# A change to a kernel

A Trainium2 kernel in raw Bass. Each change is traced through the code before it is run; then its result is given, and at the end why.

## The inputs

From the reference program:

~~~python
kernel_name = 'mk_seq_preln_d1_jaxref_r8_8ba3ef'
~~~

The reference program's inputs, by name, type and shape:

~~~text
L0_attn_x: float32 [4, 1024, 128]
L0_attn_Wq: float32 [128, 128]
L0_attn_bq: float32 [128]
L0_attn_Wk: float32 [128, 128]
L0_attn_bk: float32 [128]
L0_attn_Wv: float32 [128, 128]
L0_attn_bv: float32 [128]
L0_attn_Wo: float32 [128, 128]
L0_attn_bo: float32 [128]
L0_ffn_Wg: float32 [128, 8]
L0_ffn_Ws1: float32 [128, 256]
L0_ffn_Ws3: float32 [128, 256]
L0_ffn_Ws2: float32 [256, 128]
L0_ffn_We1: float32 [8, 128, 256]
L0_ffn_We3: float32 [8, 128, 256]
L0_ffn_We2: float32 [8, 256, 128]
~~~

## The kernel

This version passes the check below. Parts that the changes do not touch are left out, as marked.

~~~python
from contextlib import ExitStack
import concourse.bass as bass
from concourse import mybir
F32 = mybir.dt.float32
F32R = mybir.dt.float32r
BF16 = mybir.dt.bfloat16
U32 = mybir.dt.uint32
I32 = mybir.dt.int32
ACT = mybir.ActivationFunctionType
ALU = mybir.AluOpType
AX = mybir.AxisListType.X
P = 128
D = 128
B, S = 4, 1024
H, DH = 16, 8
GH = 4
# ... lines 17 to 23 stand in the diff
SC = 4
FF = 256
NE = 8
UNITS = NE + 1
# ... lines 28 to 31 left out
ROW = D + NE
MASKED = -1.0e30
SCALE = float(DH) ** -0.5
PIECES = ([(0, j, HALF - P * j) for j in range(4)] + [(1, j, HALF) for j in range(4)]
          + [(1, 4 + j, HALF - P * j) for j in range(4)])
NPIECE = len(PIECES)
PAIRS = 2 * NPIECE
HEADS = GH * NPIECE
SLOTS_P = 6
# ... lines 41 to 82 stand in the diff
    x_tiles = x.rearrange("b (n p) d -> p (b n) d", p=P)
    out_tiles = out.rearrange("b (n p) d -> p (b n) d", p=P)
    with ExitStack() as ctx:
        def sb(name, shape, dt=F32, where=ctx):
            return where.enter_context(nc.sbuf_tensor(name, shape, dt))
        ident = sb("ident", [P, P])
# ... lines 89 to 92 left out
        neg_half = sb("neg_half", [P, TB])
        w13_hi = sb("w13_hi", [P, UNITS, 2 * FF], F32R)
        w13_lo = sb("w13_lo", [P, UNITS, 2 * FF], F32R)
        w2 = sb("w2", [P, UNITS, 2, D])
        with ExitStack() as attn:
# ... lines 98 to 109 stand in the diff
        feed_forward(nc, keep, heads_out, inverse, out_tiles)
def prepare(nc, keep, x_tiles, Wq, bq, Wk, bk, Wv, bv, Wo, bo, Wg, q_parts, k_parts):
    ident, x_all = keep["ident"], keep["x_all"]
    semaphores = []
    with ExitStack() as ctx:
        def sb(name, shape, dt=F32):
            return ctx.enter_context(nc.sbuf_tensor(name, shape, dt))
        def pair(name, shape, dt=F32):
            return [sb(f"{name}{s}", shape, dt) for s in range(2)]
        def sem(name):
            semaphores.append(nc.alloc_semaphore(name))
            return semaphores[-1]
        def sems(name):
            return [sem(f"{name}{s}") for s in range(2)]
        w_raw = sb("w_raw", [P, 4, D])
# ... lines 125 to 130 stand in the diff
        rstd = sb("rstd", [P, T])
        xn = pair("xn", [P, SC, D])
        xh = pair("xh", [P, SC * P], F32R)
        xl = pair("xl", [P, SC * P], F32R)
        qf, kf = pair("qf", [P, HALF]), pair("kf", [P, HALF])
        qh, kh = pair("qh", [P, HALF], F32R), pair("kh", [P, HALF], F32R)
        ql, kl = pair("ql", [P, HALF], F32R), pair("kl", [P, HALF], F32R)
# ... lines 138 to 152 stand in the diff
            sp.dma_start(x_all[:, 0:TB, :], x_tiles[:, 0:TB, :]).then_inc(x_in, 16)
            for n, w in enumerate((Wq, Wk, Wv, Wo)):
                sp.dma_start(w_raw[:, n, :], w).then_inc(w_in, 16)
            for n, b in enumerate((bq, bk)):
                sp.dma_start(bias_cols[:, n:n + 1], b.rearrange("(p a) -> p a", a=1)).then_inc(b_in, 16)
            for n, b in enumerate((bv, bo)):
# ... lines 159 to 161 left out
            for b in range(1, B):
                sp.dma_start(x_all[:, TB * b:TB * b + TB, :], x_tiles[:, TB * b:TB * b + TB, :]).then_inc(x_in, 16)
                sp.wait_ge(x_in, 16 * (b + 1))
            for s in range(2):
                sp.sem_inc(stored[s], STORED)
            with sp.Fori(0, B) as b:
                for s in range(2):
                    cols = slice(HALF * s, HALF * s + HALF)
                    qd = q_parts[bass.ds(b, 1), :, :, cols].rearrange("b h r c -> (b h) r c")
# ... lines 171 to 173 left out
                    sp.dma_start(qd[:, DH:2 * DH, :], qh[s][:].bitcast(F32)).then_inc(stored[s], 16)
                    sp.wait_ge(kh_done[s], b + 1)
                    sp.sem_inc(passed_sync, 1)
                    sp.dma_start(kd[:, 0:DH, :], kh[s][:].bitcast(F32)).then_inc(stored[s], 16)
                    sp.wait_ge(ql_done[s], b + 2)
                    sp.sem_inc(passed_sync, 1)
                    sp.dma_start(qd[:, 0:DH, :], ql[s][:].bitcast(F32)).then_inc(stored[s], 16)
                    sp.wait_ge(kl_done[s], b + 2)
                    sp.sem_inc(passed_sync, 1)
                    sp.dma_start(kd[:, DH:2 * DH, :], kl[s][:].bitcast(F32)).then_inc(stored[s], 16)
            for s in range(2):
# ... lines 185 to 218 stand in the diff
                nc.gpsimd.tensor_scalar(var_eps[:, t], mean_var[:, t, 1], EPS, 0.0, ALU.add, ALU.add).then_inc(eps_done, 1)
                pool.wait_ge(eps_done, c + 1)
                nc.gpsimd.tensor_tensor(rstd[:, t], var_eps[:, t], keep["neg_half"][:, 0:SC], ALU.pow).then_inc(rstd_done, 1)
            def low_parts(c):
                b, s = divmod(c, 2)
                pool.wait_ge(stored[s], STORED * b + STORED)
                for full, high, low, h_done, l_done in ((qf, qh, ql, qh_done, ql_done), (kf, kh, kl, kh_done, kl_done)):
                    pool.wait_ge(h_done[s], b + 1)
                    nc.gpsimd.tensor_tensor(low[s][:], full[s][:], high[s][:].bitcast(F32), ALU.subtract).then_inc(l_done[s], 1)
# ... lines 228 to 230 left out
            for c in range(2 * B + 2):
                if c < 2 * B:
                    root(c)
                    fill(c)
# ... lines 235 to 237 left out
        def _(dve):
# ... lines 239 to 247 left out
            def normalise(c):
                b, s = divmod(c, 2)
                dve.wait_ge(rstd_done, c + 1)
                dve.wait_ge(xT_done[s], b + 1)
                for t in range(SC):
                    n = SC * c + t
                    ins = nc.vector.tensor_scalar(xn[s][:, t, :], x_all[:, n, :], mean_var[:, n, 0:1], rstd[:, n:n + 1], ALU.subtract, ALU.mult)
                ins.then_inc(xn_done[s], 1)
            def low_part(c):
                b, s = divmod(c, 2)
                dve.wait_ge(xh_done[s], b + 1)
                nc.vector.tensor_tensor(xl[s][:], ps[:, s, :], xh[s][:].bitcast(F32), ALU.subtract).then_inc(xl_done[s], 1)
            def keep_values(c):
                b, s = divmod(c, 2)
                dve.wait_ge(v_done[s], b + 2)
                src = ps[:, 6 + s, :].rearrange("p (j g c) -> p j g c", j=SC, g=GB)
                bias = keep["row_consts"][:, 0:1, :].rearrange("p a (g c) -> p a g c", g=GB).to_broadcast([P, SC, GB, GH * DH])
                dst = keep["v_all"][:, GB * b:GB * b + GB, SC * s:SC * s + SC, :].rearrange("p g j c -> p j g c")
                nc.vector.tensor_tensor(dst, src, bias, ALU.add).then_inc(v_out[s], 1)
# ... lines 267 to 270 left out
            for c in range(2 * B + 2):
                if c < 2 * B:
                    normalise(c)
                if c == 0:
                    dve.wait_ge(w_hi_done, 2)
                    nc.vector.tensor_tensor(w_lo[:], w_psum[:, 0:3, :], w_hi[:].bitcast(F32), ALU.subtract).then_inc(w_ready, 1)
                if c == 2:
                    dve.wait_ge(b_in, 16 * 5)
                if c > 1:
                    keep_values(c - 2)
                if c + 1 < 2 * B:
# ... lines 282 to 287 stand in the diff
            act.wait_ge(wT_done, 1)
            nc.scalar.activation(w_hi[:], w_psum[:, 0:3, :], ACT.Copy).then_inc(w_hi_done, 1)
            nc.scalar.activation(keep["woT"][:], w_psum[:, 3, :], ACT.Copy).then_inc(w_hi_done, 1)
            act.wait_ge(b_in, 16 * 5)
# ... lines 292 to 295 left out
            def q_and_k(b, s):
                for full, high, f_done, h_done, mm_done, l_done, col in (
# ... lines 298 to 303 left out
                    act.wait_ge(stored[s], STORED * b + STORED)
# ... lines 305 to 311 left out
            for s in range(2):
                act.sem_inc(qf_done[s], 1)
                act.sem_inc(kf_done[s], 1)
            high_part(0, 0)
# ... lines 316 to 321 stand in the diff
            pe.wait_ge(ident_ready, 1)
            for n in range(4):
                ins = nc.tensor.transpose(ps[:, 7, D * n:D * n + D], w_raw[:, n, :], ident[:])
            ins.then_inc(wT_done, 1)
            def transpose_rows(b, s):
                pe.wait_ge(xn_done[s], b + 1)
                pe.wait_ge(xl_done[s], b + 1)
                for t in range(SC):
                    ins = nc.tensor.transpose(ps[:, s, P * t:P * t + P], xn[s][:, t, :], ident[:])
                ins.then_inc(xT_done[s], 1)
            def project(b, s):
# ... lines 333 to 340 left out
                for t in range(SC):
                    o, c = ps[:, 6 + s, P * t:P * t + P], slice(P * t, P * t + P)
# ... lines 343 to 356 left out
            pe.wait_ge(w_ready, 1)
            with pe.Fori(0, B - 1) as b:
                batch(b, True)
            batch(B - 1, False)
# ... lines 361 to 367 stand in the diff
        def sb(name, shape, dt=F32):
            return ctx.enter_context(nc.sbuf_tensor(name, shape, dt))
        def sem(name):
            return ctx.enter_context(nc.semaphore(name))
        def sems(name, n):
            return [sem(f"{name}{s}") for s in range(n)]
# ... lines 374 to 435 stand in the diff
                    for half in range(2):
                        sp.wait_ge(heads_free[half], 16 * GH * n)
                    for b in range(B - 1):
                        sp.dma_start(sums[:, b, :], sums_of(heads_out, b)).then_inc(sums_in, 16)
                if n == NG - 1:
# ... lines 441 to 444 left out
                if n + 1 < NG:
                    put_max(n + 1)
            store_heads(NG - 1, 1)
            for half in range(2):
                sp.wait_ge(heads_free[half], 16 * GH * NG)
            sp.wait_ge(sums_in, 16 * 2 * (B - 1))
# ... lines 451 to 475 stand in the diff
                nc.gpsimd.tensor_tensor(rows, rows, keep["row_consts"][:, 1:2, :].to_broadcast([P, TB, D]), ALU.add).then_inc(bias_added, 1)
            for u in range(UNITS):
                pool.wait_ge(ffw_hi, u + 1)
                nc.gpsimd.tensor_tensor(keep["w13_lo"][:, u, :], raw_up(u), keep["w13_hi"][:, u, :].bitcast(F32), ALU.subtract).then_inc(ffw_lo, 1)
            split_max(0)
            for n in range(NG):
                for c in range(NPIECE):
                    if c in DIAGONAL:
# ... lines 484 to 490 stand in the diff
            def exp_head(n, c, h):
                i = HEADS * n + GH * c + h
                if h == 0 and NPIECE * n + c >= SLOTS_P:
                    act.wait_ge(values_done, NPIECE * n + c - SLOTS_P + 1)
                w = PIECES[c][2]
# ... lines 496 to 498 left out
            def copy_out(n, half):
                act.wait_ge(values_done, NPIECE * n + (NPIECE if half else 4))
                if n > 0:
                    act.wait_ge(heads_free[half], 16 * GH * n)
                nc.scalar.activation(heads[:, half, :], ps_out[:], ACT.Copy).then_inc(copied_out, 1)
            load_keys(act, 0)
            for u in range(UNITS):
                for n, w in enumerate((We1[u], We3[u]) if u < NE else (Ws1, Ws3)):
# ... lines 507 to 514 left out
            for n in range(NG):
                for c in range(NPIECE):
                    for h in range(GH):
                        exp_head(n, c, h)
                    if c == LATE_AT and n > 0:
                        copy_out(n - 1, 1)
                    if c == HALF_AT:
                        copy_out(n, 0)
            copy_out(NG - 1, 1)
# ... lines 524 to 616 stand in the diff
                    pe.wait_ge(v_ready, n + 1)
                if c in (0, 4) and 2 * n + half > 0:
                    pe.wait_ge(copied_out, 2 * n + half)
                if c in DIAGONAL:
                    pe.wait_ge(mask_done, len(DIAGONAL) * n + DIAGONAL[c] + 1)
# ... lines 622 to 644 stand in the diff
                        for late in VALUES_LATE:
                            values(n - 1, late)
                    for early in VALUES_AT.get(c, ()):
                        values(n, early)
            for late in VALUES_LATE:
                values(NG - 1, late)
def feed_forward(nc, keep, heads_out, inverse, out_tiles):
    x_rows = nc.dram_tensor("x_rows", (B * S + 1, ROW), F32).ap()
    y_rows = nc.dram_tensor("y_rows", (SLOTS * P, D), F32).ap()
    with ExitStack() as ctx:
        def sb(name, shape, dt=F32):
            return ctx.enter_context(nc.sbuf_tensor(name, shape, dt))
        gathers = [ctx.enter_context(nc.semaphore(f"gathered{i}")) for i in range(4)]
        ff = dict(
            row_gathers=gathers[:2], output_gathers=gathers[2:],
            x_hi=sb("x_hi_all", [P, B, S], F32R),
            x_lo=sb("x_lo_all", [P, B, S], F32R),
            position=sb("position", [P, TOP, T], U32),
            place=sb("place", [P, NE, T]),
# ... lines 664 to 674 left out
def sums_of(heads_out, b):
    return heads_out[H * b:H * b + H, DH:DH + 1, :].rearrange("h a (q c) -> h (a q) c", c=P)
def inverse_of(inverse, b):
    return inverse[H * b:H * b + H, :].rearrange("h (q c) -> (h q) c", c=P)
def route(nc, keep, ff, heads_out, inverse, x_rows):
    ident, x_all = keep["ident"], keep["x_all"]
    with ExitStack() as ctx:
        def sb(name, shape, dt=F32):
            return ctx.enter_context(nc.sbuf_tensor(name, shape, dt))
        def pair(name, shape, dt=F32):
            return [sb(f"{name}{s}", shape, dt) for s in range(2)]
        def sem(name):
            return ctx.enter_context(nc.semaphore(name))
        def sems(name):
            return [sem(f"{name}{s}") for s in range(2)]
        o_raw = pair("o_raw", [P, HALF])
        over_sums = pair("over_sums", [P, HALF])
        last_sums = sb("last_sums", [P, P])
        oT = pair("oT", [P, HALF])
# ... lines 694 to 697 left out
        xn = pair("xn2", [P, SC, D])
        xT = pair("xT2", [P, HALF])
# ... lines 700 to 723 left out
        before = sb("before", [P, NE, NE])
        base, end = sb("base", [P, NE]), sb("end", [P, NE])
# ... lines 726 to 733 left out
        ps = ctx.enter_context(nc.psum_tensor("ps_route", [P, 8, 512], F32))
        o_in, o_done, y_done, x1_done = sems("o_in"), sems("o_done"), sems("y_done"), sems("x1_done")
        stats_step, mv_done, eps_done, rstd_done = sem("stats_step2"), sem("mv_done2"), sem("eps_done2"), sem("rstd_done2")
        xn_done, xT_done, xT_out, logit_done, gate_exp = sems("xn_done2"), sems("xT_done2"), sems("xT_out2"), sems("logit_done"), sems("gate_exp")
        sums_in, sums_done = sem("sums_in"), sem("sums_done")
        xh_done, xl_done, xn_free = sems("xh_done2"), sems("xl_done2"), sems("xn_free2")
        const_step, chain, row_zero, rows_out, weights_done = sem("const_step"), sem("chain"), sem("row_zero"), sem("rows_out2"), sem("weights_done")
        member_done, counted, counts_out, scanned = sem("member_done"), sem("counted"), sem("counts_out"), sem("scanned")
        block = ctx.enter_context(nc.Block())
        CONSTS = 16
        @block.sync
        def _(sp):
            def load_heads(c):
                b, s = divmod(c, 2)
                rows, cols = slice(H * b, H * b + H), slice(HALF * s, HALF * s + HALF)
                sp.wait_ge(o_done[s], b + 1)
                sp.dma_start(o_raw[s][:], heads_out[rows, 0:DH, cols]).then_inc(o_in[s], 16)
                sp.dma_start(over_sums[s][:], inverse[rows, cols].rearrange("h (a c) -> h a c", a=1).to_broadcast([H, DH, HALF])).then_inc(o_in[s], 16)
            def store_rows(c):
                b, s = divmod(c, 2)
                sp.wait_ge(xn_done[s], b + 1)
                sp.dma_start(x_rows[S * b + HALF * s:S * b + HALF * s + HALF, 0:D].rearrange("(t p) d -> p t d", p=P), xn[s][:]).then_inc(xn_free[s], 16)
# ... lines 756 to 763 left out
            sp.dma_start(x_rows[B * S:B * S + 1, :], zero_row[:]).then_inc(rows_out, 16)
# ... lines 765 to 771 left out
            sp.dma_start(x_rows[0:B * S, D:ROW].rearrange("(t p) e -> p t e", p=P), weights[:]).then_inc(rows_out, 16)
            sp.wait_ge(rows_out, 32)
# ... lines 774 to 776 left out
        def _(pool):
# ... lines 778 to 780 left out
            for m, pattern, p_step in ((descending, [[-1, NE]], 0), (numbers, [[1, NE]], 0), (tile_counts, [[P, T]], 0),
                                       (run_tokens, [[0, NE], [P, T]], 0), (slot_numbers, [[1, SLOTS + BATCH]], 0),
                                       (ff["iota"], [[1, P]], 0), (ff["slot_index"], [[P, SLOTS + BATCH]], 1)):
                nc.gpsimd.iota(m[:], pattern=pattern, base=NE if m is descending else 0, channel_multiplier=p_step,
                               allow_small_or_imprecise_dtypes=True).then_inc(const_step, 1)
            pool.wait_ge(const_step, 11)
            nc.gpsimd.affine_select(out=upper[:], in_=upper[:], compare_op=ALU.is_ge, fill=0.0, base=0,
                                    pattern=[[1, P]], channel_multiplier=-1).then_inc(const_step, 1)
            nc.gpsimd.affine_select(out=earlier[:], in_=earlier[:], compare_op=ALU.is_gt, fill=0.0, base=0,
                                    pattern=[[1, NE], [-1, NE]], channel_multiplier=0).then_inc(const_step, 1)
            nc.gpsimd.affine_select(out=same_expert[:], in_=same_expert[:], compare_op=ALU.is_gt, fill=0.0, base=0,
                                    pattern=[[1, P]], channel_multiplier=-1).then_inc(const_step, 1)
            pool.wait_ge(const_step, 14)
            nc.gpsimd.affine_select(out=same_expert[:], in_=same_expert[:], compare_op=ALU.is_ge, fill=0.0, base=0,
                                    pattern=[[-T, P // T], [0, T]], channel_multiplier=1).then_inc(const_step, 1)
            nc.gpsimd.tensor_copy(starts[:, 1, :], run_tokens[:].rearrange("p e t -> p (e t)")).then_inc(const_step, 1)
            for c in range(2 * B):
                pool.wait_ge(mv_done, c + 1)
                nc.gpsimd.tensor_scalar(var_eps[:, SC * c:SC * c + SC], mean_var[:, SC * c:SC * c + SC, 1], EPS, 0.0, ALU.add, ALU.add).then_inc(eps_done, 1)
                pool.wait_ge(eps_done, c + 1)
                nc.gpsimd.tensor_tensor(rstd[:, SC * c:SC * c + SC], var_eps[:, SC * c:SC * c + SC], keep["neg_half"][:, 0:SC], ALU.pow).then_inc(rstd_done, 1)
        @block.vector
        def _(dve):
            def tokens_of(c):
                return x_all[:, SC * c:SC * c + SC, :]
            def divide(c):
# ... lines 807 to 809 left out
                nc.vector.tensor_tensor(oT[s][:], o_raw[s][:], over_sums[s][:], ALU.mult).then_inc(o_done[s], 1)
            def statistics(c):
                b, s = divmod(c, 2)
                dve.wait_ge(y_done[s], b + 2)
                nc.vector.tensor_tensor(tokens_of(c), ps[:, s, :].rearrange("p (t d) -> p t d", t=SC), tokens_of(c), ALU.add).then_inc(x1_done[s], 1)
# ... lines 815 to 821 left out
            def normalise(c):
                b, s = divmod(c, 2)
                dve.wait_ge(rstd_done, c + 1)
# ... lines 825 to 830 left out
            def low_part(c):
                b, s = divmod(c, 2)
                dve.wait_ge(xT_out[s], b + 1)
                nc.vector.tensor_tensor(ff["x_lo"][:, b, HALF * s:HALF * s + HALF], ps[:, 2 + s, :],
                                        ff["x_hi"][:, b, HALF * s:HALF * s + HALF].bitcast(F32), ALU.subtract).then_inc(xl_done[s], 1)
# ... lines 836 to 909 left out
            then(nc.vector.tensor_tensor(ff["place"][:].rearrange("p e t -> p (e t)"), inclusive, starts[:, 0, :], ALU.add))
# ... lines 911 to 921 left out
        def _(act):
            for s in range(2):
                act.sem_inc(gate_exp[s], 1)
            def copy_rows(c):
# ... lines 926 to 928 left out
                nc.scalar.activation(ff["x_hi"][:, b, HALF * s:HALF * s + HALF], ps[:, 2 + s, :], ACT.Copy).then_inc(xh_done[s], 1)
# ... lines 930 to 941 left out
        def _(pe):
# ... lines 943 to 986 left out
def experts(nc, keep, ff, x_rows, y_rows):
    ident = keep["ident"]
    with ExitStack() as ctx:
        def sb(name, shape, dt=F32):
            return ctx.enter_context(nc.sbuf_tensor(name, shape, dt))
        def sem(name):
            return ctx.enter_context(nc.semaphore(name))
        def sems(name, n=2):
            return [sem(f"{name}{s}") for s in range(n)]
        RING = 2 * BATCH
# ... lines 997 to 1003 left out
        rows = sb("rows", [P, RING, ROW])
# ... lines 1005 to 1017 left out
        reached, looked_up, ids_step, ids_done = sem("reached"), sem("looked_up"), sem("ids_step"), sem("ids_done")
        gathered, wt_step, wt_done = ff["row_gathers"], sem("wt_step"), sem("wt_done")
        xT_done, xh_done, xl_done = sem("xT_done3"), sem("xh_done3"), sem("xl_done3")
        up_done, act_done, hid_done = sem("up_done"), sem("act_done"), sem("hid_done")
        hT_done, hT_out, down_done, y_out = sem("hT_done"), sem("hT_out"), sem("down_done"), sem("y_out")
        y_free = sems("y_free")
        place_step = sem("place_step")
        passed = sem("passed3")
# ... lines 1026 to 1036 left out
        def wait_free(eng, semaphore, count):
            if not isinstance(count, int) or count > 0:
                eng.wait_ge(semaphore, count)
        @block.sync
        def _(sp):
# ... lines 1042 to 1050 left out
        def _(pool):
            with pool.Fori(0, ITERS) as it:
                for g in range(2):
# ... lines 1054 to 1057 left out
                    for i in range(BATCH):
                        nc.gpsimd.indirect_dma_start(rows[:, BATCH * g + i, :], None, x_rows,
                                                     bass.IndirectOffsetOnAxis(ap=tokens[g][i][:, 0:1], axis=0)).then_inc(gathered[g], 16)
        @block.vector
        def _(dve):
# ... lines 1063 to 1067 left out
            def find_tokens(q, g):
                dve.wait_ge(looked_up, q + 1)
                nc.vector.tensor_tensor(within[:], ff["slot_index"][:, bass.ds(BATCH * q, BATCH)], ps_run[:, :, P], ALU.subtract).then_inc(ids_step, 1)
# ... lines 1071 to 1074 left out
                nc.vector.reduce_sum(n_passed[:], passed_by[:], AX).then_inc(ids_step, 1)
# ... lines 1076 to 1109 left out
                nc.vector.tensor_tensor(placed[:], ff["place"][:].rearrange("p e t -> p t e"), ff["chosen"][k][:], ALU.mult).then_inc(place_step, 1)
# ... lines 1111 to 1117 left out
        def _(act):
# ... lines 1119 to 1137 left out
        def _(pe):
# ... lines 1139 to 1187 left out
def combine(nc, keep, ff, y_rows, out_tiles):
    x_all = keep["x_all"]
    with ExitStack() as ctx:
        def sb(name, shape, dt=F32):
            return ctx.enter_context(nc.sbuf_tensor(name, shape, dt))
        def sem(name):
            return ctx.enter_context(nc.semaphore(name))
        def sems(name, n=2):
            return [sem(f"{name}{s}") for s in range(n)]
# ... lines 1197 to 1210 left out
        def _(sp):
# ... lines 1212 to 1220 left out
        def _(pool):
# ... lines 1222 to 1230 left out
        def _(dve):
# ... lines 1232 to 1237 left out
            def body(it, s, more):
                rows = x_all[:, bass.ds(TB * it + SC * s, SC), :]
# ... lines 1240 to 1263 left out
        def _(act):
# ... lines 1265 to 1273 left out
        def _(pe):
# ... lines 1275 to 1301 left out
def kernel(**inputs):
# ... lines 1303 to 1307 left out
    for name in _INS:
        a = np.ascontiguousarray(inputs[name])
        arrays[f"in_{name}"] = a
        args.append(nc.dram_tensor(f"in_{name}", a.shape, mybir.dt.from_np(a.dtype), kind="ExternalInput").ap())
# ... lines 1312 to 1315 left out
~~~

## The check

Each version is built for the chip and then run in the instruction-level simulator with its race detector on. The run must end, and the outputs must be finite and agree with the reference within bounds. A version can fail by a data race, a semaphore race, a deadlock, NaN or inf, wrong values, a read of memory that it has not written, or a refusal by the build. The simulator fills memory that was never written with NaN and refuses most reads of bytes that still belong to an earlier tile. The race detector takes semaphore waits and drains, with what follows from them, as order. Queue order serves between TensorE's matmuls and transposes, except in the row-tile case below; on another engine it does not order a compute instruction's write after an earlier compute instruction's read, whatever the distance. It also counts as data races, when nothing orders them, two engines on one PSUM bank and 32-partition quadrant, reads included; two matmuls from different row tiles of one tiling mode into one bank and quadrant; and two Pool instructions in which different Q7 cores both read or both write the same 16 partitions, the cores being counted from each operand's start partition. A wait on an engine's compute instruction covers its earlier compute instructions. Most reads of SBUF or PSUM bytes last written under another tensor's name are refused, padding included.

## Change 1, to the kernel above

~~~diff
--- before.py
+++ after.py
@@ -17,7 +17,7 @@
 GB = H // GH
 NG = B * GB
 ROWS = P // GH
-RING4 = 4
+PARTS = 3 * DH
 T = B * S // P
 TB = S // P
 HALF = S // 2
@@ -41,42 +41,36 @@
 DIAGONAL = {c: i for i, c in enumerate(c for c, (half, j, w) in enumerate(PIECES) if j >= 4 * half)}
 VALUES_AT = {2: (0,), 5: (1, 2, 3), 6: (4,), 7: (5,), 8: (6,), 9: (7,), 10: (8,)}
 VALUES_LATE = (9, 10, 11)
-LATE_AT, HALF_AT = 1, 5
+LATE_AT, HALF_AT, SPLIT_AT = 1, 5, 9
 def first_query(c):
     half, j, w = PIECES[c]
     return HALF * (half + 1) - w
-LOWER = [
-    ([(4, 0, 512)], (32, 1)),
-    ([(5, 0, 512)], (40, 1)),
-    ([(6, 0, 512)], (48, 1)),
-    ([(7, 0, 512)], (59, 1)),
-    ([(2, 0, 128), (3, 0, 384)], (23, 1)),
-    ([(6, 512, 128), (7, 512, 384)], (55, 1)),
-    ([(1, 0, 128), (2, 128, 128), (5, 512, 128), (6, 640, 128)], None),
-]
-CORNERS = [([(i, P * i, P) for i in range(4)], (5, 8)), ([(i, P * i, P) for i in range(4, 8)], (36, 9))]
-SETS = []
-for _pair in range(2):
-    SETS += [(_pair, False) + LOWER[_k] for _k in (0, 1, 4)] + [(_pair, True) + CORNERS[0]]
-    SETS += [(_pair, False) + LOWER[_k] for _k in (2, 5)] + [(_pair, True) + CORNERS[1]]
-    SETS += [(_pair, False) + LOWER[_k] for _k in (3, 6)]
-NSET = len(SETS)
-EARLY = 7
+NSEG = S // ROWS
+ORDER = [i // 2 if i % 2 else NSEG - 1 - i // 2 for i in range(NSEG)]
+EARLY = 12
 TURN_AFTER = 2
-SETS_AFTER = [2, 3, 4, 5, 7, 9, 11, 13, 15, 16, 17, 18]
-KROWS = 3 * DH
-def sets_at(c):
+def segments_after():
+    score = [2 * (w + 120) for _, _, w in PIECES for _ in range(2)]
+    seg = [ROWS * (i + 1) + 85 for i in ORDER[EARLY:] + ORDER[:EARLY]]
+    out, at = [], 0
+    for t in range(PAIRS):
+        while at < NSEG and sum(seg[:at]) + seg[at] / 2 <= sum(seg) * sum(score[:t + 1]) / sum(score):
+            at += 1
+        out.append(at)
+    return out[:-1] + [NSEG]
+SEGS_AFTER = segments_after()
+def segments_at(t):
     out = []
-    for t in range(SETS_AFTER[c - 1] if c else 0, SETS_AFTER[c]):
-        s = t + EARLY
-        out.append((1, s) if s < NSET else (2, s - NSET))
+    for v in range(SEGS_AFTER[t - 1] if t else 0, SEGS_AFTER[t]):
+        s = v + EARLY
+        out.append((1, s) if s < NSEG else (2, s - NSEG))
     return out
 def buffer_use(m, s):
-    return NSET * m + s + max(0, m - 1) + (m > 0 and s > TURN_AFTER)
+    return NSEG * m + s + max(0, m - 1) + (m > 0 and s > TURN_AFTER)
 def turn_use(m):
-    return NSET * (m + 1) + m + (TURN_AFTER + 1 if m + 1 < NG else 0)
+    return NSEG * (m + 1) + m + (TURN_AFTER + 1 if m + 1 < NG else 0)
 def layer_kernel(nc, x, Wq, bq, Wk, bk, Wv, bv, Wo, bo, Wg, Ws1, Ws3, Ws2, We1, We3, We2, out):
-    q_parts = nc.dram_tensor("q_parts", (B, H, 2 * DH, S), F32).ap()
+    q_parts = nc.dram_tensor("q_parts", (B, H, 2 * DH + 2, S), F32).ap()
     k_parts = nc.dram_tensor("k_parts", (B, H, 2 * DH, S), F32).ap()
     heads_out = nc.dram_tensor("heads_out", (B * H, DH + 1, S), F32).ap()
     inverse = nc.dram_tensor("inverse", (B * H, S), F32).ap()
@@ -98,12 +92,11 @@
             keep = dict(
                 ident=ident, x_all=x_all, woT=woT, row_consts=row_consts, neg_half=neg_half, wg=wg,
                 w13_hi=w13_hi, w13_lo=w13_lo, w2=w2,
-                below=sb("below", [P, GH, P], BF16, attn),
-                corner=sb("corner", [P, GH, ROWS], BF16, attn),
+                mask_bf=sb("mask_bf", [P, S], BF16, attn),
                 v_all=sb("v_all", [P, NG, TB, GH * DH], F32, attn),
-                q_rows=[sb(f"q_rows{i}", [P, S], F32R, attn) for i in range(RING4)],
-                k_rows=[sb(f"k_rows{i}", [P, S], F32R, attn) for i in range(RING4)],
-                v_one=[sb(f"v_one{i}", [P, TB, GH, ROWS], F32, attn) for i in range(3)],
+                q_diag=[sb(f"q_diag{i}", [P, S // ROWS, GH, ROWS], F32R, attn) for i in range(3)],
+                k_rows=[sb(f"k_rows{i}", [P, S], F32R, attn) for i in range(3)],
+                v_one=[sb(f"v_one{i}", [P, TB, GH, ROWS], F32, attn) for i in range(2)],
             )
             prepare(nc, keep, x_tiles, Wq, bq, Wk, bk, Wv, bv, Wo, bo, Wg, q_parts, k_parts)
             attention(nc, keep, q_parts, k_parts, heads_out, inverse, Ws1, Ws3, Ws2, We1, We3, We2)
@@ -125,6 +118,7 @@
         w_hi = sb("w_hi", [P, 3, D], F32R)
         w_lo = sb("w_lo", [P, 3, D], F32R)
         bias_cols = sb("bias_cols", [P, 2])
+        zeros = sb("zeros", [P, S])
         stats = sb("stats", [P, T, 6])
         mean_var = sb("mean_var", [P, T, 2])
         var_eps = sb("var_eps", [P, T])
@@ -138,15 +132,16 @@
         ps = ctx.enter_context(nc.psum_tensor("ps_prep", [P, 8, 512], F32))
         x_in, w_in, b_in, mat_in = sem("x_in"), sem("w_in"), sem("b_in"), sem("mat_in")
         consts, ident_ready, wT_done, w_hi_done = sem("consts"), sem("ident_ready"), sem("wT_done"), sem("w_hi_done")
-        w_ready, pool_fills = sem("w_ready"), sem("pool_fills")
+        w_ready, fills, pool_fills = sem("w_ready"), sem("fills"), sem("pool_fills")
         stats_step, mv_done, eps_done, rstd_done = sem("stats_step"), sem("mv_done"), sem("eps_done"), sem("rstd_done")
         xn_done, xT_done, xh_done, xl_done = sems("xn_done"), sems("xT_done"), sems("xh_done"), sems("xl_done")
         q_done, k_done, v_done = sems("q_done"), sems("k_done"), sems("v_done")
         qf_done, kf_done, qh_done, kh_done = sems("qf_done"), sems("kf_done"), sems("qh_done"), sems("kh_done")
         ql_done, kl_done, v_out = sems("ql_done"), sems("kl_done"), sems("v_out")
-        stored = sems("stored")
+        stored, rows_out = sems("stored"), sem("rows_out")
         passed, passed_sync = sem("passed0"), sem("passed_sync")
         block = ctx.enter_context(nc.Block())
+        FILLS = 9
         STORED = 16 * 4
         @block.sync
         def _(sp):
@@ -185,34 +180,32 @@
                 sp.wait_ge(stored[s], STORED * (B + 1))
         @block.gpsimd
         def _(pool):
-            below, corner = keep["below"], keep["corner"]
+            mask = keep["mask_bf"]
             nc.gpsimd.memset(ident[:], 0.0).then_inc(consts, 1)
-            nc.gpsimd.memset(corner[:], 0.0).then_inc(consts, 1)
-            nc.gpsimd.memset(below[:], 1.0).then_inc(consts, 1)
-            pool.wait_ge(consts, 3)
+            nc.gpsimd.memset(mask[:], 0.0).then_inc(consts, 1)
+            pool.wait_ge(consts, 2)
             nc.gpsimd.affine_select(out=ident[:], in_=ident[:], compare_op=ALU.not_equal, fill=1.0, base=0,
                                     pattern=[[-1, P]], channel_multiplier=1).then_inc(ident_ready, 1)
+            pool.wait_ge(ident_ready, 1)
             nc.gpsimd.memset(keep["neg_half"][:], -0.5).then_inc(consts, 1)
-            pool.wait_ge(consts, 4)
+            pool.wait_ge(consts, 3)
             def fill(c):
                 if c == 0:
-                    pool.wait_ge(rstd_done, 1)
                     for h in range(GH):
-                        r = slice(ROWS * h, ROWS * h + ROWS)
-                        nc.gpsimd.affine_select(out=corner[r, :, :], in_=corner[r, :, :], compare_op=ALU.not_equal, fill=MASKED, base=0,
-                                                pattern=[[0, GH], [-1, ROWS]], channel_multiplier=1).then_inc(pool_fills, 1)
-                        pool.wait_ge(pool_fills, 2 * h + 1)
-                        nc.gpsimd.affine_select(out=below[r, :, :], in_=below[r, :, :], compare_op=ALU.is_gt, fill=0.0, base=0,
-                                                pattern=[[ROWS, GH], [-1, P]], channel_multiplier=1).then_inc(pool_fills, 1)
-                        pool.wait_ge(pool_fills, 2 * h + 2)
+                        m = mask[ROWS * h:ROWS * h + ROWS, S - ROWS:S]
+                        nc.gpsimd.affine_select(out=m, in_=m, compare_op=ALU.is_ge, fill=MASKED, base=0,
+                                                pattern=[[-1, ROWS]], channel_multiplier=1).then_inc(ident_ready, 1)
+                        pool.wait_ge(ident_ready, 2 + h)
+                    nc.gpsimd.memset(zeros[:], 0.0).then_inc(pool_fills, 1)
                 if 1 <= c <= 3:
                     i = c - 1
-                    nc.gpsimd.memset(keep["v_one"][i][:], 0.0).then_inc(pool_fills, 1)
                     nc.gpsimd.memset(keep["k_rows"][i][:].bitcast(F32), 1.0).then_inc(pool_fills, 1)
-                    pool.wait_ge(pool_fills, 2 * GH + 3 * i + 2)
-                    nc.gpsimd.memset(keep["v_one"][i][:, :, :, DH:DH + 1], 1.0).then_inc(pool_fills, 1)
+                    if i < 2:
+                        nc.gpsimd.memset(keep["v_one"][i][:], 0.0).then_inc(pool_fills, 1)
+                        pool.wait_ge(pool_fills, 1 + 3 * i + 2)
+                        nc.gpsimd.memset(keep["v_one"][i][:, :, :, DH:DH + 1], 1.0).then_inc(pool_fills, 1)
                 if c == 4:
-                    nc.gpsimd.memset(keep["k_rows"][3][:].bitcast(F32), 1.0).then_inc(pool_fills, 1)
+                    nc.gpsimd.memset(keep["q_diag"][2][:].bitcast(F32), 0.0).then_inc(pool_fills, 1)
             def root(c):
                 t = slice(SC * c, SC * c + SC)
                 pool.wait_ge(mv_done, c + 1)
@@ -282,6 +275,8 @@
                     statistics(c + 1)
                 if c < 2 * B:
                     low_part(c)
+                if c in (1, 2):
+                    nc.vector.memset(keep["q_diag"][c - 1][:].bitcast(F32), 0.0).then_inc(fills, 1)
         @block.scalar
         def _(act):
             w_psum = ps[:, 7, :].rearrange("p (n d) -> p n d", n=4)
@@ -316,6 +311,9 @@
             with act.Fori(0, B - 1) as b:
                 batch(b, True)
             batch(B - 1, False)
+            act.wait_ge(pool_fills, FILLS)
+            act.dma_start(q_parts.rearrange("b h r c -> (b h) r c")[:, 2 * DH:2 * DH + 2, :], zeros[:]).then_inc(rows_out, 16)
+            act.wait_ge(rows_out, 16)
         @block.tensor
         def _(pe):
             pe.wait_ge(w_in, 64)
@@ -361,7 +359,7 @@
     nc.clear_and_free_semaphores(semaphores)
     nc.all_engine_barrier()
 def attention(nc, keep, q_parts, k_parts, heads_out, inverse, Ws1, Ws3, Ws2, We1, We3, We2):
-    q_rows, k_rows, v_one = keep["q_rows"], keep["k_rows"], keep["v_one"]
+    q_diag, k_rows, v_one = keep["q_diag"], keep["k_rows"], keep["v_one"]
     q_flat = q_parts.rearrange("b h r c -> (b h) r c")
     k_flat = k_parts.rearrange("b h r c -> (b h) r c")
     with ExitStack() as ctx:
@@ -374,62 +372,63 @@
         probs = sb("probs", [P, SLOTS_P, GH, HALF])
         heads = sb("heads", [P, 2, HALF])
         sums = sb("sums", [P, B - 1, P])
-        partial = [sb(f"partial{i}", [P, GH, 64]) for i in range(2)]
-        neg_max = sb("neg_max", [P, GH * TB])
-        neg_parts = sb("neg_parts", [P, 2 * GH * TB], F32R)
-        neg_rows = sb("neg_rows", [2 * GH * TB, P])
+        masked = [sb(f"masked{i}", [P, S // (i + 1)], BF16) for i in range(2)]
+        row_max = [sb(f"row_max{i}", [P, NSEG]) for i in range(2)]
+        neg_full = sb("neg_full", [NSEG, P])
+        neg_max = sb("neg_max", [NSEG, 2, P], F32R)
         def raw_up(u):
             return probs[:, u // GH, u % GH, :]
         ps_scores = ctx.enter_context(nc.psum_tensor("ps_scores", [P, 3, 512], F32))
-        ps_max = ctx.enter_context(nc.psum_tensor("ps_max", [P, 2, 2, 512], F32))
+        ps_max = ctx.enter_context(nc.psum_tensor("ps_max", [P, 2, S], F32))
         ps_out = ctx.enter_context(nc.psum_tensor("ps_out", [P, 512], F32))
-        qk_in, max_in, heads_free = sems("qk_in", RING4), sems("max_in", RING4), sems("heads_free", 2)
+        qk_in, max_in, heads_free = sems("qk_in", 3), sems("max_in", 3), sems("heads_free", 2)
         scores_done, exp_done, mask_done = sem("scores_done"), sem("exp_done"), sem("mask_done")
         values_done, copied_out, v_ready = sem("values_done"), sem("copied_out"), sem("v_ready")
-        set_done, buffer_read, max_done = sem("set_done"), sem("buffer_read"), sem("max_done")
-        neg_hi, neg_done, turned, partial_ready = sem("neg_hi"), sem("neg_done"), sem("turned"), sem("partial_ready")
+        seg_done, buffer_read = sem("seg_done"), sem("buffer_read")
+        neg_hi, neg_done, turned = sem("neg_hi"), sem("neg_done"), sem("turned")
         sums_in, sums_done, w2_in = sem("sums_in"), sem("sums_done"), sem("w2_in")
         bias_added, ffw_hi, ffw_lo, ffw_in = sem("bias_added"), sem("ffw_hi"), sem("ffw_lo"), sem("ffw_in")
         block = ctx.enter_context(nc.Block())
         QK_IN, MAX_IN = 16 * 4 * GH, 16 * 2 * GH
         def load_queries(eng, n):
-            slot = n % RING4
+            slot = n % 3
             for h in range(GH):
-                r, rows = ROWS * h, q_flat[n * GH + h]
-                eng.dma_start(q_rows[slot][r:r + 2 * DH, :].bitcast(F32), rows).then_inc(qk_in[slot], 16)
-                eng.dma_start(q_rows[slot][r + 2 * DH:r + KROWS, :].bitcast(F32), rows[DH:2 * DH, :]).then_inc(qk_in[slot], 16)
+                r = ROWS * h
+                rows = q_flat[n * GH + h].rearrange("r (i c) -> r i c", c=ROWS)
+                eng.dma_start(q_diag[slot][r + DH:r + PARTS + 2, :, h, :].bitcast(F32), rows).then_inc(qk_in[slot], 16)
+                eng.dma_start(q_diag[slot][r:r + DH, :, h, :].bitcast(F32), rows[DH:2 * DH, :, :]).then_inc(qk_in[slot], 16)
         def load_keys(eng, n):
-            slot = n % RING4
+            slot = n % 3
             for h in range(GH):
                 r, rows = ROWS * h, k_flat[n * GH + h]
-                eng.dma_start(k_rows[slot][r:r + 2 * DH, :].bitcast(F32), rows).then_inc(qk_in[slot], 16)
-                eng.dma_start(k_rows[slot][r + 2 * DH:r + KROWS, :].bitcast(F32), rows[0:DH, :]).then_inc(qk_in[slot], 16)
+                eng.dma_start(k_rows[slot][r + DH:r + PARTS, :].bitcast(F32), rows).then_inc(qk_in[slot], 16)
+                eng.dma_start(k_rows[slot][r:r + DH, :].bitcast(F32), rows[0:DH, :]).then_inc(qk_in[slot], 16)
         @block.sync
         def _(sp):
             def put_max(m):
-                slot = m % RING4
-                sp.wait_ge(buffer_read, turn_use(m) + 1)
+                slot = m % 3
+                sp.wait_ge(neg_done, m + 1)
                 for h in range(GH):
                     for part in range(2):
-                        r, c = ROWS * h + KROWS + part, GH * TB * part + TB * h
-                        sp.dma_start(q_rows[slot][r:r + 1, :].rearrange("a (i c) -> a i c", c=P).bitcast(F32),
-                                     neg_rows[c:c + TB, :]).then_inc(max_in[slot], 16)
+                        r = ROWS * h + PARTS + part
+                        sp.dma_start(q_diag[slot][r:r + 1, :, h, :].bitcast(F32),
+                                     neg_max[:, part, ROWS * h:ROWS * h + ROWS].bitcast(F32)).then_inc(max_in[slot], 16)
             def store_heads(n, half):
                 sp.wait_ge(copied_out, 2 * n + half + 1)
                 for h in range(GH):
                     sp.dma_start(heads_out[GH * n + h, :, HALF * half:HALF * half + HALF],
                                  heads[ROWS * h:ROWS * h + DH + 1, half, :]).then_inc(heads_free[half], 16)
             load_queries(sp, 0)
-            for n in range(1, RING4):
-                load_queries(sp, n)
-                load_keys(sp, n)
-                if n == 2:
-                    put_max(0)
+            load_queries(sp, 1)
+            load_keys(sp, 1)
+            put_max(0)
+            load_queries(sp, 2)
+            load_keys(sp, 2)
             for n in range(NG):
-                if n > 0 and n + 3 < NG:
+                if n > 0 and n + 2 < NG:
                     sp.wait_ge(scores_done, PAIRS * n)
-                    load_queries(sp, n + 3)
-                    load_keys(sp, n + 3)
+                    load_queries(sp, n + 2)
+                    load_keys(sp, n + 2)
                 if n > 0:
                     store_heads(n - 1, 1)
                 if n == NG - 3:
@@ -451,25 +450,22 @@
         @block.gpsimd
         def _(pool):
             def spread_values(n):
-                if n > 2:
-                    pool.wait_ge(values_done, NPIECE * (n - 2))
+                if n > 1:
+                    pool.wait_ge(values_done, NPIECE * (n - 1))
                 src = keep["v_all"][:, n, :, :].rearrange("p j (h d) -> p j h d", h=GH)
-                nc.gpsimd.tensor_copy(v_one[n % 3][:, :, :, 0:DH], src).then_inc(v_ready, 1)
+                nc.gpsimd.tensor_copy(v_one[n % 2][:, :, :, 0:DH], src).then_inc(v_ready, 1)
             def split_max(m):
-                pool.wait_ge(max_done, m + 1)
+                pool.wait_ge(buffer_read, turn_use(m) + 1)
                 if m > 0:
-                    pool.wait_ge(turned, m)
-                nc.gpsimd.tensor_copy(neg_parts[:, 0:GH * TB], neg_max[:]).then_inc(neg_hi, 1)
+                    pool.wait_ge(max_in[(m - 1) % 3], MAX_IN * ((m - 1) // 3 + 1))
+                nc.gpsimd.tensor_copy(neg_max[:, 0, :], neg_full[:]).then_inc(neg_hi, 1)
                 pool.wait_ge(neg_hi, m + 1)
-                nc.gpsimd.tensor_tensor(neg_parts[:, GH * TB:2 * GH * TB], neg_max[:], neg_parts[:, 0:GH * TB].bitcast(F32),
-                                        ALU.subtract).then_inc(neg_done, 1)
+                nc.gpsimd.tensor_tensor(neg_max[:, 1, :], neg_full[:], neg_max[:, 0, :].bitcast(F32), ALU.subtract).then_inc(neg_done, 1)
             def mask(n, c):
                 pool.wait_ge(exp_done, HEADS * n + GH * c + GH)
                 view = probs[:, c % SLOTS_P, :, 0:P]
                 nc.gpsimd.affine_select(out=view, in_=view, compare_op=ALU.is_ge, fill=0.0, base=0,
                                         pattern=[[0, GH], [1, P]], channel_multiplier=-1).then_inc(mask_done, 1)
-            for i in range(2):
-                nc.gpsimd.memset(partial[i][:], MASKED).then_inc(partial_ready, 1)
             spread_values(0)
             for b in range(B):
                 rows = keep["x_all"][:, TB * b:TB * b + TB, :]
@@ -484,7 +480,7 @@
                         mask(n, c)
                     if c == 4 and n + 1 < NG:
                         spread_values(n + 1)
-                    if c == 7 and n + 1 < NG:
+                    if c == SPLIT_AT and n + 1 < NG:
                         split_max(n + 1)
         @block.scalar
         def _(act):
@@ -524,93 +520,64 @@
             act.wait_ge(w2_in, 16 * UNITS)
         @block.vector
         def _(dve):
-            def reduce_set(m, s):
-                pair, corner, segments, place = SETS[s]
-                dve.wait_ge(set_done, NSET * m + s + 1)
-                banks = ps_max[:, buffer_use(m, s) % 2, :, :]
-                mine = partial[m % 2][:, 2 * pair:2 * pair + 2, :]
-                if place is None:
-                    src = banks.rearrange("p e (b k) -> p e b k", b=4)
-                    for a in range(2):
-                        dst = mine[:, :, 32 * a + 12:32 * a + 21:8]
-                        ins = nc.vector.reduce_max(dst, src[:, :, 2 * a:2 * a + 2, :], AX)
-                else:
-                    first, step = place
-                    dst = mine[:, :, first:first + 3 * step + 1:step]
-                    ins = nc.vector.reduce_max(dst, banks.rearrange("p e (b k) -> p e b k", b=4), AX)
-                ins.then_inc(buffer_read, 1)
-            def finish_max(m):
-                dve.wait_ge(buffer_read, buffer_use(m, NSET - 1) + 1)
+            def reduce_segment(m, s):
+                i = ORDER[s]
+                n = ROWS * (i + 1)
+                dve.wait_ge(seg_done, NSEG * m + s + 1)
+                if buffer_use(m, s) > 1:
+                    dve.wait_ge(buffer_read, buffer_use(m, s) - 1)
+                nc.vector.tensor_tensor_reduce(masked[s % 2][:, 0:n], ps_max[:, buffer_use(m, s) % 2, 0:n], keep["mask_bf"][:, S - n:S],
+                                               1.0, 2.0 * MASKED, ALU.add, ALU.max, row_max[m % 2][:, i:i + 1]).then_inc(buffer_read, 1)
+            def negate(m):
+                dve.wait_ge(turned, m + 1)
                 if m > 0:
                     dve.wait_ge(neg_done, m)
-                nc.vector.tensor_reduce(out=neg_max[:], in_=partial[m % 2][:].rearrange("p h (i k) -> p (h i) k", k=8), axis=AX,
-                                        op=ALU.max, negate=True).then_inc(max_done, 1)
-            def take_turned(m):
-                dve.wait_ge(turned, m + 1)
-                if m > 0:
-                    dve.wait_ge(max_in[(m - 1) % RING4], MAX_IN * ((m - 1) // RING4 + 1))
-                nc.vector.tensor_copy(neg_rows[:], ps_max[0:2 * GH * TB, turn_use(m) % 2, 0, 0:P]).then_inc(buffer_read, 1)
-            dve.wait_ge(partial_ready, 2)
-            for s in range(NSET):
-                reduce_set(0, s)
-            finish_max(0)
+                nc.vector.tensor_scalar(neg_full[:], ps_max[0:NSEG, turn_use(m) % 2, 0:P], -1.0, None, ALU.mult).then_inc(buffer_read, 1)
+            for s in range(NSEG):
+                reduce_segment(0, s)
             for s in range(EARLY):
-                reduce_set(1, s)
+                reduce_segment(1, s)
                 if s == TURN_AFTER:
-                    take_turned(0)
+                    negate(0)
             for n in range(NG):
-                for c in range(NPIECE):
-                    for dm, s in sets_at(c):
+                for t in range(PAIRS):
+                    for dm, s in segments_at(t):
                         if n + dm < NG:
-                            reduce_set(n + dm, s)
-                        if dm == 1 and s == NSET - 1 and n + 1 < NG:
-                            finish_max(n + 1)
+                            reduce_segment(n + dm, s)
                         if dm == 2 and s == TURN_AFTER and n + 1 < NG:
-                            take_turned(n + 1)
+                            negate(n + 1)
             dve.wait_ge(sums_in, 16 * (B - 1))
             nc.vector.reciprocal(sums[:], sums[:]).then_inc(sums_done, 1)
         @block.tensor
         def _(pe):
             def scores(n, c, pair):
                 half, j, w = PIECES[c]
-                i, slot, q = PAIRS * n + 2 * c + pair, n % RING4, first_query(c)
+                i, slot, q = PAIRS * n + 2 * c + pair, n % 3, first_query(c)
                 if c == 0 and pair == 0:
-                    pe.wait_ge(max_in[slot], MAX_IN * (n // RING4 + 1))
+                    pe.wait_ge(max_in[slot], MAX_IN * (n // 3 + 1))
                 if i >= 1:
                     pe.wait_ge(exp_done, 2 * i - 1)
                 for e in range(2):
-                    r = ROWS * (2 * pair + e)
-                    rows = slice(r, r + KROWS + 2)
+                    h = 2 * pair + e
+                    rows = slice(ROWS * h, ROWS * h + PARTS + 2)
                     ins = nc.tensor.matmul(ps_scores[:, (2 * i + e) % 3, 0:w], k_rows[slot][rows, P * j:P * j + P],
-                                           q_rows[slot][rows, q:q + w], start=True, stop=True)
+                                           q_diag[slot][rows, q // ROWS:(q + w) // ROWS, h, :], start=True, stop=True)
                 ins.then_inc(scores_done, 1)
-            def max_set(m, s):
-                pair, corner, segments, _ = SETS[s]
-                slot, use = m % RING4, buffer_use(m, s)
+            def segment(m, s):
+                slot, use, i = m % 3, buffer_use(m, s), ORDER[s]
+                n = ROWS * (i + 1)
                 if s == 0:
-                    pe.wait_ge(qk_in[slot], QK_IN * (m // RING4 + 1))
+                    pe.wait_ge(qk_in[slot], QK_IN * (m // 3 + 1))
                 if use >= 2:
                     pe.wait_ge(buffer_read, use - 1)
-                at = 0
-                for k, (i, key, n) in enumerate(segments):
-                    for e in range(2):
-                        r = ROWS * (2 * pair + e)
-                        rows = slice(r, r + KROWS)
-                        ins = nc.tensor.matmul(ps_max[:, use % 2, e, at:at + n], q_rows[slot][rows, P * i:P * i + P],
-                                               k_rows[slot][rows, key:key + n], start=not corner or k == 0, stop=not corner)
-                    at += n
-                if corner:
-                    for g in range(GH):
-                        for e in range(2):
-                            r = ROWS * (2 * pair + e)
-                            out = ps_max[:, use % 2, e, :].rearrange("p (a k) -> p a k", k=P)[:, :, ROWS * g:ROWS * g + ROWS]
-                            ins = nc.tensor.matmul(out, keep["below"][r:r + ROWS, g, :], keep["corner"][r:r + ROWS, :, :],
-                                                   start=False, stop=g == GH - 1)
-                ins.then_inc(set_done, 1)
+                for k0 in range(0, n, HALF):
+                    w = min(HALF, n - k0)
+                    ins = nc.tensor.matmul(ps_max[:, use % 2, k0:k0 + w], q_diag[slot][:, i, :, :].rearrange("p h r -> p (h r)"),
+                                           k_rows[slot][:, k0:k0 + w], start=True, stop=True)
+                ins.then_inc(seg_done, 1)
             def turn_max(m):
-                pe.wait_ge(neg_done, m + 1)
-                pe.wait_ge(buffer_read, turn_use(m) - 1)
-                nc.tensor.transpose(ps_max[0:2 * GH * TB, turn_use(m) % 2, 0, 0:P], neg_parts[:].bitcast(F32), keep["ident"][:]).then_inc(turned, 1)
+                pe.wait_ge(buffer_read, max(turn_use(m) - 1, buffer_use(m, NSEG - 1) + 1))
+                nc.tensor.transpose(ps_max[0:NSEG, turn_use(m) % 2, 0:P], row_max[m % 2][:], keep["ident"][:]).then_inc(turned, 1)
             def values(n, c):
                 half, j, w = PIECES[c]
                 if c == 0:
@@ -622,23 +589,22 @@
                 else:
                     pe.wait_ge(exp_done, HEADS * n + GH * c + GH)
                 for h in range(GH):
-                    ins = nc.tensor.matmul(ps_out[ROWS * h:ROWS * h + ROWS, HALF - w:HALF], v_one[n % 3][:, j, h, :],
+                    ins = nc.tensor.matmul(ps_out[ROWS * h:ROWS * h + ROWS, HALF - w:HALF], v_one[n % 2][:, j, h, :],
                                            probs[:, c % SLOTS_P, h, 0:w], start=c in (0, 4), stop=c in (3, NPIECE - 1))
                 ins.then_inc(values_done, 1)
-            for s in range(NSET):
-                max_set(0, s)
+            for s in range(NSEG):
+                segment(0, s)
             for s in range(EARLY):
-                max_set(1, s)
+                segment(1, s)
                 if s == TURN_AFTER:
                     turn_max(0)
             for n in range(NG):
                 for c in range(NPIECE):
-                    sets = sets_at(c)
                     for pair in range(2):
                         scores(n, c, pair)
-                        for dm, s in sets[0:1] if pair == 0 else sets[1:]:
+                        for dm, s in segments_at(2 * c + pair):
                             if n + dm < NG:
-                                max_set(n + dm, s)
+                                segment(n + dm, s)
                             if dm == 2 and s == TURN_AFTER and n + 1 < NG:
                                 turn_max(n + 1)
                     if c == LATE_AT and n > 0:
~~~

### Trace

1. Hunks in order.
- Constants: `PARTS = 24`, `SPLIT_AT = 9`, `NSEG = 32`, `ORDER` = 31, 0, 30, 1, …, `EARLY = 12`, `segments_at`, `buffer_use`/`turn_use` on NSEG.
- `q_parts` grows to 18 rows.
- keep: `mask_bf` [P,1024] bf16, three `q_diag` [P,32,4,32], three `k_rows`, two `v_one`.
- prepare: `zeros`; semaphores `fills`, `rows_out`; `FILLS = 9`; new Pool fills; DVE memsets of `q_diag[0..1]`; ACT DMA of `zeros` into `q_parts` rows 16:18.
- attention: `masked`, `row_max`, `neg_full`, `neg_max`; `ps_max` [P,2,1024]; ring of 3; `seg_done`.
- New loads, `put_max`, `split_max`, `reduce_segment`, `negate`, `segment`, `turn_max`; `values` on `n % 2`.

2. `pool_fills` count: c=0 gives 1; c=1 gives 3 (total 4); c=2 gives 3 (7); c=3 gives 1 (8); c=4 gives 1 (9). This equals `FILLS`. The inner waits are 3 for i=0 and 6 for i=1, each reached by the `v_one` zero memset. The ACT DMA reads `zeros` after `act.wait_ge(pool_fills, FILLS)` and is waited by `rows_out`. Sizes: 64·2·1024 = 128·1024.

3. Pool neighbours in prepare. The four `affine_select`s on `mask` quadrants are separated by `pool.wait_ge(ident_ready, 2 + h)`; `ident_ready` is 1 before them, so 2..5 match. PE's `wait_ge(ident_ready, 1)` is met first by the ident select, since Pool waits for 1 before the later increments. The dropped `pool.wait_ge(rstd_done, 1)`: the first select starts at partition 0, so its cores match those of `root(0)`; the h=1 select follows a wait on the h=0 select, which covers earlier Pool work. The `zeros` memset follows the wait for 5.

4. Mask sense. `m[p,i]` is kept at 0 where p−i ≥ 0 and is MASKED otherwise. Segment i has output partition 32h+r = query 32i+r and keys 0:32(i+1). `mask_bf[:, S-n:S]` puts the masked block on the last 32 keys: key i' allowed when i' ≤ r. Causal.

5. Contraction. q rows per head: 0:8 qh, 8:16 ql, 16:24 qh, 24:26 zeros. k rows: 0:8 kh, 8:16 kh, 16:24 kl, the rest 1.0. That sums to qh·kh+ql·kh+qh·kl. `segment` uses all 128 partitions; `q_diag` off-diagonal blocks and rows 26:32 are zero from the memsets, rows 24:26 are re-zeroed by every load. All bytes of both operands are written. `QK_IN` = 16 DMAs × 16, matching 8 + 8 DMAs.

6. Space. q_diag 48 KiB, k_rows 12, v_one 8, mask 2 against the old 16+16+12+1.25: growth about 25 KiB, plus about 4 KiB locally. The total needs the left-out lines 89–92; the visible part in attention is near 190 KiB with `x_all`. PSUM is 3+4+1 = 8 banks. `masked[0]` has 1024 columns for even s (n up to 1024); odd s has i ≤ 15, n ≤ 512, fitting `masked[1]`.

7. Does `load_queries(n+2)` overwrite a slot in use? Slot (n+2)%3 held group n−1; `sp.wait_ge(scores_done, PAIRS * n)` covers scores n−1 and the earlier segments of n−1 on PE. It also orders after `put_max(n-1)`, through the `max_in` wait in `scores`. Segments of n+2 start late in group n and wait `qk_in`. SP issues the load at the top of trip n, so no cycle forms.

8. `put_max(m)` writes rows 24:26 of slot m%3, which `segment(m, ·)` reads. Chain: `neg_done` ← `split_max` waits `buffer_read ≥ turn_use(m)+1` (negate) ← `turned` ← PE after all segments of m. Ordered, and after `qk_in` too.

9. `buffer_read` numbering. m=0: uses 0..31; m=1: s=0..2 give 32..34; `turn_use(0)` = 35; s=3 gives 36. m=2: s=0 gives 65; `buffer_use(1,31)` = 64; `turn_use(1)` = 64+1+3 = 68; s=3 gives 64+3+1+1 = 69. Contiguous, parity alternates, and `pe.wait_ge(buffer_read, use - 1)` frees the PSUM half.

10. `masked` write after write. Reduce with use u waits `buffer_read ≥ u−1`, so uses up to u−2 are complete. `masked[s % 2]` was last written at s−2: use u−2, or u−3 across a turn. Covered. Across groups s=31 to s=0 the parity alternates. `row_max[m%2]` columns differ per segment.

11. `row_max` reuse. `turn_max(m)` reads `row_max[m%2]`; `reduce_segment(m+2, 0)` writes it a group later, after `negate(m)` waited `turned ≥ m+1`. For m=0: negate(0) is in the prologue, reduce(2,0) in group 0. Within group n, reduce(n+2) writes `row_max[n%2]` and turn(n+1) reads the other. The read waits max(34, 32) for m=0 and max(67, 65) for m=1, covering all reduces of m.

12. Last group, m=15. Does `turn_max(15)` issue? In n=14, `dm == 2 and s == TURN_AFTER and n + 1 < NG` holds. `buffer_use(15,31)` = 480+31+14+1 = 526; `turn_use(15)` = 512+15 = 527; wait max(526, 527) = 527, reached when reduce 526 ends. Bank parity 1; use 525 is done. Negate brings 528 = Pool's wait.

13. Deadlock around `SPLIT_AT = 9`. Pool in group n blocks at c=9 on negate(n+1), having issued masks for diagonals 0–3, 8, 9. Position of turn: virtual list ORDER[12:]+ORDER[:12], s=2 is v=22. Seg total = 32·528+32·85 = 19616. ORDER[12:] holds i=6..25: 32·330+1700 = 12260; adding 1109+117 gives 13486, plus half of 1077 gives 14024, fraction 0.715. Scores per piece 4(w+120): w+120 = 632, 504, 376, 248, 632×4, 632, 504, 376, 248; total 6048. Cumulative after c=7 is 4288 (0.709); after c=8 pair 0 it is 4604 (0.761). The turn falls at t=16. PE before that needs values ≤5, with masks 0–3, and `copied_out` for half 0, whose `heads_free` wait depends on SP's earlier stores. All precede the blocks. values(n,8) at c=10 needs mask 8, already issued. SP's `put_max(n+1)` precedes `store_heads(n,1)`, needed by `copy_out(n+1,1)`.

14. Prologue. Pool's `split_max(0)` follows `ffw_hi` waits on ACT, which depend on ACT's own loads (lines 507–514, left out). SP's `put_max(0)` precedes `load_queries(sp, 2)`, first needed in group 0. `segment(1, ·)` needs only loads issued earlier. No cycle shows.

15. `neg_full`/`neg_max`. Negate waits `neg_done ≥ m`; split waits `max_in` of m−1. The tiles start at partition 0, so cores match other Pool work. DMA shapes are [32,32] to [1,32,32]; `neg_max[i, part, 32h+r]` matches query 32i+r.

16. `v_one` ring of 2. `spread_values(n+1)` at c=4 waits `values_done ≥ 12n`; values(n−1, 11) issue at c=1 of group n. Correct and live. For n+1=1 the slot is fresh.

17. Legality. `tensor_tensor_reduce` takes one PSUM input spanning two banks, which the Trainium skill, Advanced Engine Details and Errata, allows. The moving operand `q_diag[rows, a:b, h, :]` is strided float32r with 32-element runs, w ≤ 512. The Trainium skill does not say whether the builder accepts it. `segment` is a 128-row tile and the transpose a full tile, sharing banks behind `buffer_read` waits.

18. Weighing. No certain fault was found. Remaining risks are SBUF space and builder acceptance of the new instruction. The riskiest new access is `put_max` writing rows that `segment` reads, closed by `sp.wait_ge(neg_done, m + 1)`. The forecast is a pass.

Verdict before the run: it passes the check (chance of passing: 66 in 100).

### Result

The version passed the check. It also gave the right result on a Trainium2 chip.

## Why change 1 passed

A near version failed with a data race:

~~~text
RaceCondition: Single-core race (core 0)
WRITE(masked) without proper synchronization with prior op WRITE(masked) which is DVE instruction #116, but this WRITE is only synchronized with DVE instructions through #115.
Prior Instruction I-3517 : DVE TENSOR_TENSOR_REDUCE_ADD_MAX wait:S[seg_done]>=1 out=[dt.bfloat16@masked_set:[[1024, 128], [1, 1024]], dt.float32@row_max0_set+31:[[32, 128], [1, 1]]] in=[dt.float32@ps_max_set:[[2048, 128], [1, 1024]], dt.bfloat16@mask_bf_set:[[1024, 128], [1, 1024]], -2000000000000000000000000000000, 1] isa_opcode=174 verify=True op_name=TENSOR_TENSOR_REDUCE_ADD_MAX rd1_en=True subdim=0 shape=CustomDveShape.TTSS imm2=0.0 row=1 perf_max=0 stateful=False 
[cut]
~~~

From that version to this one:

~~~diff
--- before.py
+++ after.py
@@ -373,5 +373,5 @@
         heads = sb("heads", [P, 2, HALF])
         sums = sb("sums", [P, B - 1, P])
-        masked = sb("masked", [P, S], BF16)
+        masked = [sb(f"masked{i}", [P, S // (i + 1)], BF16) for i in range(2)]
         row_max = [sb(f"row_max{i}", [P, NSEG]) for i in range(2)]
         neg_full = sb("neg_full", [NSEG, P])
@@ -525,5 +525,7 @@
                 n = ROWS * (i + 1)
                 dve.wait_ge(seg_done, NSEG * m + s + 1)
-                nc.vector.tensor_tensor_reduce(masked[:, 0:n], ps_max[:, buffer_use(m, s) % 2, 0:n], keep["mask_bf"][:, S - n:S],
+                if buffer_use(m, s) > 1:
+                    dve.wait_ge(buffer_read, buffer_use(m, s) - 1)
+                nc.vector.tensor_tensor_reduce(masked[s % 2][:, 0:n], ps_max[:, buffer_use(m, s) % 2, 0:n], keep["mask_bf"][:, S - n:S],
                                                1.0, 2.0 * MASKED, ALU.add, ALU.max, row_max[m % 2][:, i:i + 1]).then_inc(buffer_read, 1)
             def negate(m):
~~~

The tightest place is the throw-away output of `reduce_segment`. Every `tensor_tensor_reduce` writes `masked` from column 0, and nothing printed reads it. The near version had one `masked` tile and only `dve.wait_ge(seg_done, NSEG * m + s + 1)`. The message shows the gap: the second write is "only synchronized with DVE instructions through #115", while the prior write, I-3517, is #116. The second writer is cut from the message; it is likely segment s=1. Its matmuls have use 1, so `if use >= 2` gives PE no wait on `buffer_read`, and `seg_done` carries no order from the first reduce.

The deciding rule comes from the check and the message: queue order on DVE does not order two writes; only a semaphore wait or drain does.

The passing version alternates `masked[s % 2]` and adds `dve.wait_ge(buffer_read, buffer_use(m, s) - 1)`. Use u starts after u−1 increments, so uses 0 to u−2 are complete. The previous writer of the same tile is use u−2, or u−3 across a turn: use 36 (m=1, s=3) waits for 35 and follows use 33. PE's `pe.wait_ge(buffer_read, use - 1)` ahead of `seg_done` gives the same order, so the alternation likely removes the race alone (not run). `masked[1]` has 512 columns; odd s has i ≤ 15, n ≤ 512. The near version on a chip: not run.

The trace in hindsight. Step 10 decided it: it traced `masked[s % 2]` against the `buffer_read` wait, the lines the near version lacked. Step 18 ranked `put_max` riskiest; the only failure shown lies in `masked`.

Step 6 is false in "near 190 KiB": the printed tiles live in attention, with `x_all`, add up to about 206 KiB per partition, close to the roughly 208 KiB usable; the version fits, with far less room than the step implied.

Step 13's "diagonals 0–3, 8, 9" holds: the diff shows `mask` before `split_max` in the Pool loop. Steps 6 and 14 rested on left-out lines; step 17 left builder acceptance open. The pass settles SBUF space, the two-bank PSUM input, the strided float32r operand and the absence of deadlock.

To carry over. When a VectorE reduction is issued repeatedly with a dummy elementwise output, treat that output as a real buffer: find the previous writer of the same tile and a semaphore wait, direct or through another engine, that covers it, starting with the first trips where `if use >= 2` guards skip the waits.
